# A change to a kernel

A Trainium2 kernel in raw Bass. Each change is traced through the code before it is run; then its result is given, and at the end why.

## The inputs

The reference program's inputs, by name, type and shape:

~~~text
x: float32 [6250, 128]
src: int32 [100000]
dst: int32 [100000]
edge_attr_16: float32 [100000, 16]
L0_gnn_Wq: float32 [128, 128]
L0_gnn_Wk: float32 [128, 128]
L0_gnn_Wv: float32 [128, 128]
L0_gnn_W0: float32 [128, 128]
L0_gnn_ln1_g: float32 [128]
L0_gnn_ln1_b: float32 [128]
L0_gnn_fc1_w: float32 [128, 512]
L0_gnn_fc1_b: float32 [512]
L0_gnn_fc2_w: float32 [512, 128]
L0_gnn_fc2_b: float32 [128]
L0_gnn_ln2_g: float32 [128]
L0_gnn_ln2_b: float32 [128]
L1_gnn_req_emb: float32 [1, 16]
L1_gnn_W1f: float32 [160, 128]
L1_gnn_b1f: float32 [128]
L1_gnn_W2f: float32 [128, 128]
L1_gnn_b2f: float32 [128]
L1_gnn_W1b: float32 [160, 128]
L1_gnn_b1b: float32 [128]
L1_gnn_W2b: float32 [128, 128]
L1_gnn_b2b: float32 [128]
L1_gnn_Wu: float32 [128, 128]
L1_gnn_bu: float32 [128]
L1_gnn_eps: float32 [1]
~~~

## The kernel

This version passes the check below. Parts that the changes do not touch are left out, as marked.

~~~python
from contextlib import ExitStack
import concourse.bass as bass
from concourse import mybir
F32 = mybir.dt.float32
BF16 = mybir.dt.bfloat16
I32 = mybir.dt.int32
ALU = mybir.AluOpType
ACT = mybir.ActivationFunctionType
AX_X = mybir.AxisListType.X
ds = bass.ds
P = 128
N = 6250
D = 128
E = 100000
H = 8
DH = D // H
FF = 512
FC = FF // P
EA = 16
HALF = E // 2
EPS = 1e-5
BIG = 1e30
NT = 125
TILES = N // NT
GRP = 5
GROUPS = TILES // GRP
assert TILES * NT == N and GROUPS * GRP == TILES
G = 4
CH = G * P
VT = 2 * TILES
BASE1 = -(-(HALF + CH) // CH) * CH
END1 = BASE1 + HALF
CP = 32
AW = DH + 1
RW = H * AW
LW = D + 1
U = 6
LAG = 4
TR, TC = 88, 3
TE = TR * TC
ITERS = -(-((E + (CH - 1) * (TILES + 1)) // CH + LAG) // U)
assert ITERS * U + LAG <= TE
MAGIC = 1.5 * 2 ** 23
BASE = 8
EP, EQ = 125, 400
def gnn_kernel(nc, x, src, dst, ea, wq, wk, wv, w0, ln1g, ln1b, fc1w, fc1b, fc2w, fc2b, ln2g, ln2b,
               req, w1f, b1f, w2f, b2f, w1b, b1b, w2b, b2b, wu, bu, eps, out):
    with ExitStack() as ctx:
        def dram(name, shape, dt):
            return nc.dram_tensor(name, shape, dt, kind="Internal").ap()
        def sb(name, shape, dt=F32):
            return ctx.enter_context(nc.sbuf_tensor(name, shape, dt))
        def sem(name):
            return ctx.enter_context(nc.semaphore(name))
# ... lines 55 to 66 left out
        xs = sb("xs", [P, TILES * D])
        ident = sb("ident", [P, P])
# ... lines 69 to 74 left out
        w0_sb = sb("w0_sb", [P, D])
        fc1_sb = sb("fc1_sb", [P, FF])
        fc2_sb = sb("fc2_sb", [P, FC, D])
        fc1b_sb = sb("fc1b_sb", [P, FC])
        rows = sb("rows", [P, 5, D])
        w1x = sb("w1x", [P, 2 * D])
# ... lines 81 to 91 left out
        eps_ln = sb("eps_ln", [P, 1])
# ... lines 93 to 99 left out
        ARENA = 38000
        arena = sb("arena", [P, ARENA])
        top = [0]
        def carve(n, start=None):
            if start is not None:
                top[0] = start
            a = arena[:, top[0]:top[0] + n]
            top[0] += n
            assert top[0] <= ARENA, top[0]
            return a
        PENW = CH + 8
        acc0 = carve((TILES + 1) * RW, 0)
# ... lines 112 to 157 left out
        spos = carve(VT)
        hotv = carve(VT)
        col = carve(8 * TC)
        tbe = carve(16 * 2 + 12)
        av = carve(GRP * D, (TILES + 1) * RW)
        rden = carve(GRP * H)
        nT = carve(GRP * P)
        res = carve(GRP * D)
        h1 = carve(GRP * D)
        h1c = carve(GRP * D)
        ffT = carve(FC * GRP * P)
        stats = carve(GRP * 6)
        mv = carve(GRP * 2)
        sd = carve(GRP)
        rs = carve(GRP)
        yst = carve(GRP * 2 * D)
        acc1 = carve((VT + 1) * LW, 0)
        late = max(top[0], (TILES + 1) * RW + 17000)
        con1 = carve(3 * G * LW, late)
        eaT = carve(2 * P)
        deg3 = carve(GRP * 3)
# ... lines 179 to 182 left out
        dcol1 = carve(U * G)
        idx1 = carve(U * G).bitcast(I32)
        late_end = top[0]
        aT = carve(GRP * P * 3, late_end - (U * G * D + U * CH + 2 * CH + U * P + 2 * U * G))
        degT = carve(GRP * P)
        fin = carve(GRP * D)
        fstats = carve(GRP * 6)
        fmv = carve(GRP * 2)
        fsd = carve(GRP)
        frs = carve(GRP)
        fout = carve(GRP * D)
        fx = carve(3 * GRP * D)
        ps = ctx.enter_context(nc.psum_tensor("ps", [P, 8 * 512], F32))
        def bank(b, n=1):
            return ps[:, b * 512:(b + n) * 512]
        s_zero = sem("s_zero"); s_const = sem("s_const"); s_pool = sem("s_pool")
# ... lines 199 to 207 left out
        l_ix = [sem(f"l_ix{k}") for k in range(U)]
        l_g = [sem(f"l_g{k}") for k in range(U)]
        l_hot = sem("l_hot"); l_kq = sem("l_kq"); l_kt = sem("l_kt"); l_kc = sem("l_kc"); l_prod = sem("l_prod"); l_s = sem("l_s")
        l_scr = sem("l_scr"); l_f = sem("l_f"); l_c = sem("l_c"); l_d = sem("l_d"); l_e = sem("l_e")
        l_pv = sem("l_pv"); l_agg = sem("l_agg"); l_acc = sem("l_acc"); l_over = sem("l_over"); l_dcr = sem("l_dcr"); l_rsc = sem("l_rsc"); l_at = sem("l_at"); m_over = sem("m_over")
        n_a = sem("n_a"); n_aTp = sem("n_aTp"); n_aT = sem("n_aT"); n_emb = sem("n_emb")
        n_var = sem("n_var"); n_sd = sem("n_sd"); n_h1 = sem("n_h1"); n_hTp = sem("n_hTp")
        n_hT = sem("n_hT"); n_f1 = sem("n_f1"); n_f1s = sem("n_f1s"); n_f2 = sem("n_f2")
        n_h1c = sem("n_h1c"); n_x1 = sem("n_x1"); n_x1c = sem("n_x1c"); n_xTp = sem("n_xTp"); n_xT = sem("n_xT")
        n_y = sem("n_y"); n_ys = sem("n_ys"); n_yo = sem("n_yo"); n_yfree = sem("n_yfree")
        m_zero = sem("m_zero"); m_pool = sem("m_pool")
        m_ld = [sem(f"m_ld{k}") for k in range(U)]
        m_ix = [sem(f"m_ix{k}") for k in range(U)]
# ... lines 221 to 224 left out
        f_var = sem("f_var"); f_sd = sem("f_sd"); f_out = sem("f_out"); f_dma = sem("f_dma"); f_free = sem("f_free")
# ... lines 226 to 228 left out
        v3 = lambda a, b: a.rearrange("p (b c) -> p b c", b=b)
        def bases(eng, *pairs):
            for s_, lag in pairs:
                eng.sem_inc(s_, BASE - lag)
        def counter(eng, name, start):
            c = eng.alloc_register(name)
            eng.reg_mov(c, start)
            return c
        def linker(eng, s_):
            made = eng.alloc_register("made")
            eng.reg_mov(made, 0)
            def link(ins, apart=False):
                ins.then_inc(s_, 1)
                eng.reg_add(made, made, 1)
                if apart:
                    eng.wait_ge(s_, 1)
                eng.wait_ge(s_, made)
            return link
        @block.sync
        def _(sp):
            for k, w in enumerate((wq, wk, wv)):
                sp.dma_start(wqkv[:, k * D:(k + 1) * D], w).then_inc(s_w, 16)
            sp.wait_ge(s_zero, 1)
            sp.dma_start(v3(xs[:, :], TILES)[0:NT], x.rearrange("(t p) d -> p t d", p=NT)).then_inc(s_x, 16)
            sp.dma_start(v3(dsti, 2)[0:EP], dst_halves).then_inc(s_dst, 16)
            sp.dma_start(v3(srci, 2)[0:EP], src_halves).then_inc(s_dst, 16)
# ... lines 255 to 353 left out
        def _(pool):
# ... lines 355 to 365 left out
            g.affine_select(out=blockones[:, :], in_=blockones[:, :], compare_op=ALU.is_ge, fill=0.0, base=DH - 1,
                            pattern=[[DH, H]], channel_multiplier=-1).then_inc(s_const, 1)
            g.iota(iota_row[:, :], [[1, P]], base=0, channel_multiplier=0, allow_small_or_imprecise_dtypes=True).then_inc(s_const, 1)
            g.iota(iota_col[:, :], [[0, 1]], base=0, channel_multiplier=1, allow_small_or_imprecise_dtypes=True).then_inc(s_const, 1)
# ... lines 370 to 380 left out
            with pool.Fori(0, GROUPS) as i:
                pool.wait_ge(s_q, i + 1)
                g.tensor_copy(xcp, xs[:, ds(i * (GRP * D), GRP * D)]).then_inc(s_xcp, 1)
            g.memset(arena[:, zero0:zero1 - U * kvw], 0.0).then_inc(s_init, 1)
            pool.wait_ge(s_cnt, 1)
# ... lines 386 to 389 left out
            pool.wait_ge(s_ea, 16 * 10)
            g.memset(acc0, 0.0).then_inc(s_init, 1)
            pool.wait_ge(s_qs, GROUPS + 1)
            pool.wait_ge(s_kvo, 16 * GROUPS)
            g.memset(kv[:, (U - 1) * kvw:], 0.0).then_inc(s_kz, 1)
            g.memset(kv[:, (U - 3) * kvw:(U - 1) * kvw], 0.0).then_inc(s_kz, 1)
# ... lines 396 to 413 left out
            pool.wait_ge(l_over, 3)
            g.memset(con1, 1.0).then_inc(m_pool, 1)
            g.memset(eaT, 1.0).then_inc(m_pool, 1)
            g.memset(deg3, 1.0).then_inc(m_pool, 1)
            g.memset(yg, 0.0).then_inc(m_pool, 1)
            g.memset(arena[:, late + 3 * G * LW + 2 * P + GRP * 3 + U * G * D:late_end], 0.0).then_inc(m_pool, 1)
            pool.sem_inc(n_x1c, 1)
            with pool.Fori(0, GROUPS) as i:
                pool.wait_ge(n_h1, i + 1)
                g.tensor_tensor(v3(h1c, GRP), v3(h1, GRP), rows[:, 2:3, :].to_broadcast([P, GRP, D]), ALU.add).then_inc(n_h1c, 1)
                pool.wait_ge(n_x1, i + 1)
                g.tensor_copy(xs[:, ds(i * (GRP * D), GRP * D)], res).then_inc(n_x1c, 1)
            pool.wait_ge(m_pool, 5)
            pool.wait_ge(n_yo, 32 * GROUPS)
            pool.reg_mov(slot_free, BASE - U + 1)
            pool.reg_mov(landed, 16)
            n1 = pool.value_load(iters_sb[0:1, 1:2], min_val=1, max_val=ITERS)
            yg_s = yg.rearrange("p (u g d) -> p u g d", u=U, g=G)
# ... lines 432 to 442 left out
            with pool.Fori(0, GROUPS) as i:
                pool.wait_ge(f_deg, i + 1)
                g.tensor_copy(fx[:, 2 * GRP * D:], xs[:, ds(i * (GRP * D), GRP * D)]).then_inc(f_x, 1)
        @block.scalar
        def _(act):
            a = nc.scalar
            row = lambda t: t.rearrange("(a n) -> a n", a=1)
            act.dma_start(w0_sb[:, :], w0).then_inc(s_w2, 16)
            act.dma_start(fc1_sb[:, :], fc1w).then_inc(s_w2, 16)
            act.dma_start(fc2_sb[:, :, :], fc2w.rearrange("(c p) d -> p c d", p=P)).then_inc(s_w2, 16)
            act.dma_start(fc1b_sb[:, :], fc1b.rearrange("(c p) -> p c", p=P), allow_slow_non_contiguous=True).then_inc(s_w2, 16)
            for k, t in enumerate((ln1g, ln1b, fc2b, ln2g, ln2b)):
                act.dma_start(rows[:, k, :], row(t).to_broadcast([P, D])).then_inc(s_w2, 16)
            for k, (w, b) in enumerate(((w1f, b1f), (w1b, b1b))):
                act.dma_start(w1x[:, k * D:(k + 1) * D], w[0:D, :]).then_inc(s_w2, 16)
                act.dma_start(w1r[:, k * D:(k + 1) * D], w[D + EA:D + 2 * EA, :]).then_inc(s_w2, 16)
                act.dma_start(b1row[:, k * D:(k + 1) * D], row(b)).then_inc(s_w2, 16)
            for k, w in enumerate((w2f, w2b, wu)):
                act.dma_start(w2wu[:, k * D:(k + 1) * D], w).then_inc(s_w2, 16)
            act.dma_start(burow[:, :], row(bu)).then_inc(s_w2, 16)
            act.dma_start(epsc[:, :], row(eps).to_broadcast([P, 1])).then_inc(s_w2, 16)
            act.wait_ge(s_blk, 3)
            for k, w in enumerate((w1f, w1b)):
# ... lines 466 to 472 left out
            with act.Fori(0, GROUPS) as i:
                act.wait_ge(s_xTp, i + 1)
                a.activation(xT, bank(2, 2)[:, 0:GRP * P], ACT.Copy).then_inc(s_xT, 1)
                act.wait_ge(s_kv, i + 1)
                act.wait_ge(s_kvfree, i + 1)
                a.activation(kvst[:, ds((i % 2) * (GRP * 2 * D), GRP * 2 * D)], bank(4, 4)[:, 0:GRP * 2 * D], ACT.Copy).then_inc(s_kvst, 1)
            act.wait_ge(s_wmm, 1)
            a.activation(w2u[:, 0:2 * D], bank(0)[:, 0:2 * D], ACT.Copy).then_inc(s_wcp, 1)
            act.wait_ge(s_wmm, 2)
            a.activation(w1blk[G * EA:G * EA + 1, :].rearrange("p (k g d) -> p k g d", k=2, g=G),
                         bank(1)[G * EA:G * EA + 1, 0:2 * D].rearrange("p (k d) -> p k d", k=2)[:, :, None, :].to_broadcast([1, 2, G, D]),
                         ACT.Copy).then_inc(s_wcp, 1)
            act.wait_ge(s_wmm, 3)
            a.activation(w2u[:, 0:2 * D], bank(2)[:, 0:2 * D], ACT.Copy).then_inc(s_wcp, 1)
            a.activation(dbu[:, :], bank(3)[0:3, 0:D], ACT.Copy).then_inc(s_wcp, 1)
            act.wait_ge(s_init, 3)
            n0 = act.value_load(iters_sb[0:1, 0:1], min_val=1, max_val=ITERS)
# ... lines 490 to 495 left out
            with act.Fori(0, n0) as i:
                for u in range(U):
                    into = act.value_load(tab_sb[0][0:1, ds(4 * (i * U + u) + 2, 1)], min_val=0, max_val=TILES * RW)
                    act.wait_ge(l_ld[u], landed_)
                    a.activation(dcr, v3(dcol, U)[:, u, :], ACT.Identity, bias=nj[0][:, ds(i * U + (u + LAG), 1)]).then_inc(l_dcr, 1)
                    act.wait_ge(l_kt, now)
                    act.wait_ge(l_prod, last_)
                    a.activation(v3(kts, 2)[:, u % 2, :], bank(2 + u % 2), ACT.Copy).then_inc(l_kc, 1)
                    act.wait_ge(l_agg, last_)
                    kp = keep[:, ds(i * U + u, 1)]
                    a.activation(rsc, bank(6 + (u - 4) % 2)[:, 0:H], ACT.Identity, scale=kp, bias=kp).then_inc(l_rsc, 1)
                    act.wait_ge(l_s, now)
                    a.activation(v3(stk, 2)[0:H, (u - 1) % 2, :], bank(4)[0:H, :], ACT.Copy).then_inc(l_scr, 1)
                    act.wait_ge(l_d, now)
                    dps = bank(5)[:, 0:40]
# ... lines 511 to 515 left out
                    a.activation(acc0[:, ds(into, RW)], v3(cur, 2)[:, u % 2, :], ACT.Copy)
                    act.reg_add(last_, last_, 1)
                    act.reg_add(now, now, 1)
                act.reg_add(landed_, landed_, 48)
            a.activation(mark[:, 2:3], eps_ln[:, :], ACT.Copy).then_inc(l_over, 1)
            act.wait_ge(l_over, 3)
            act.sem_inc(n_ys, 1)
            with act.Fori(0, GROUPS) as i:
                act.wait_ge(n_aTp, i + 1)
                a.activation(nT, bank(0, 2)[:, 0:GRP * P], ACT.Copy).then_inc(n_aT, 1)
                act.wait_ge(n_var, 3 * i + 1)
                a.activation(sd, v3(mv, GRP)[:, :, 1], ACT.Sqrt, bias=eps_ln[:, :]).then_inc(n_sd, 1)
                act.wait_ge(n_hTp, i + 1)
                a.activation(nT, bank(0, 2)[:, 0:GRP * P], ACT.Copy).then_inc(n_hT, 1)
                for c in range(FC):
                    act.wait_ge(n_f1, FC * i + (c + 1))
                    a.activation(v3(ffT, FC)[:, c, :], bank(4 + 2 * (c % 2), 2)[:, 0:GRP * P], ACT.Relu,
                                 bias=fc1b_sb[:, c:c + 1]).then_inc(n_f1s, 1)
                for k in (2, 3):
                    act.wait_ge(n_var, 3 * i + k)
                    a.activation(sd, v3(mv, GRP)[:, :, 1], ACT.Sqrt, bias=eps_ln[:, :]).then_inc(n_sd, 1)
                act.wait_ge(n_xTp, i + 1)
                a.activation(nT, bank(0, 2)[:, 0:GRP * P], ACT.Copy).then_inc(n_xT, 1)
                act.wait_ge(n_y, i + 1)
                act.wait_ge(n_yfree, i + 1)
                a.activation(yst, bank(4, 4)[:, 0:GRP * 2 * D], ACT.Copy).then_inc(n_ys, 1)
            act.wait_ge(m_pool, 5)
            bases(act, (m_eT, 0), (m_con, 1))
            n1 = act.value_load(iters_sb[0:1, 1:2], min_val=1, max_val=ITERS)
            hid_s = v3(hid, 2)
            con1_s = con1.rearrange("p (u g w) -> p u g w", u=3, g=G)
            with act.Fori(0, n1) as i:
                for u in range(U):
                    act.wait_ge(m_eTp, i * U + (u + 1 + BASE))
                    a.activation(v3(eaT, 2)[0:G * EA, u % 2, :], bank(4 * (u % 2))[0:G * EA, 0:P], ACT.Copy).then_inc(m_eT, 1)
                    act.wait_ge(m_hid, i * U + (u - 1 + 1 + BASE))
                    act.wait_ge(m_agg, i * U + (u - 4 + 1 + BASE))
                    a.activation(con1_s[:, (u - 1) % 3, :, 0:D], v3(hid_s[:, (u - 1) % 2, :], G), ACT.Relu).then_inc(m_con, 1)
            a.activation(mark[:, 3:4], eps_ln[:, :], ACT.Copy).then_inc(m_over, 1)
            act.wait_ge(m_over, 3)
            act.sem_inc(f_r, 1)
            with act.Fori(0, GROUPS) as i:
                act.wait_ge(f_deg, i + 1)
                a.activation(v3(fx[:, GRP * D:2 * GRP * D], GRP),
                             v3(acc1[:, ds(i * (GRP * LW) + TILES * LW, GRP * LW)], GRP)[:, :, 0:D], ACT.Copy).then_inc(f_b, 1)
                act.wait_ge(f_tp, i + 2)
                a.activation(aT, bank(0, 6)[:, :].rearrange("p (k n) -> p k n", k=3)[:, :, 0:GRP * P], ACT.Copy)
                a.activation(degT[0:3, :], bank(6, 2)[0:3, 0:GRP * P], ACT.Copy).then_inc(f_t, 1)
                act.wait_ge(f_o, i + 1)
                a.activation(fin, bank(0, 2)[:, 0:GRP * D], ACT.Relu).then_inc(f_r, 1)
                act.wait_ge(f_var, i + 1)
                a.activation(fsd, v3(fmv, GRP)[:, :, 1], ACT.Sqrt, bias=eps_ln[:, :]).then_inc(f_sd, 1)
        @block.tensor
        def _(pe):
            mm = nc.tensor.matmul
            tp = nc.tensor.transpose
            pe.wait_ge(s_const, 8)
            pe.wait_ge(s_bank, 1)
# ... lines 574 to 589 left out
            pe.wait_ge(s_cnt, 1)
            pe.wait_ge(s_kvst, GROUPS + 1)
            mm(bank(7)[:, 0:VT], ones[0:EP, :], cnt[0:EP, 0:VT]).then_inc(s_seg, 1)
            pe.wait_ge(s_w2, 16 * (9 + 6 + 5 + 8 + 3))
            pe.wait_ge(s_blk, 7)
            pe.wait_ge(s_qs, GROUPS + 1)
            for k in range(2):
                last = tp(bank(0)[:, k * D:(k + 1) * D], w2wu[:, k * D:(k + 1) * D], ident[:, :])
# ... lines 598 to 605 left out
            mm(bank(3)[0:3, 0:D], b2col[:, :], w2wu[:, 2 * D:3 * D], start=True, stop=False)
            mm(bank(3)[0:3, 0:D], sel3[:, :], burow[:, :], start=False, stop=True).then_inc(s_wmm, 1)
            pe.wait_ge(s_init, 3)
            pe.wait_ge(s_wcp, 4)
# ... lines 610 to 618 left out
            with pe.Fori(0, n0) as i:
                for u in range(U):
# ... lines 621 to 632 left out
                    pe.wait_ge(l_scr, last_)
                    mm(bank(4)[0:H, :], blockones[:, :], v3(prod, 2)[:, (u - 1) % 2, :]).then_inc(l_s, 1)
                    pe.wait_ge(l_c, now)
                    pe.wait_ge(l_e, last_)
# ... lines 637 to 641 left out
                    mm(dps[0:1, G * H:G * H + H], ucar[0:CP + H, w:w + 1], minus[:, :], start=True, stop=False)
                    mm(dps[0:1, G * H:G * H + H], both[:, 0, 0:1], minus_low[:, :], start=False, stop=True).then_inc(l_d, 1)
                    pe.wait_ge(l_pv, now)
                    pe.wait_ge(l_acc, last_)
# ... lines 646 to 651 left out
                    last.then_inc(l_agg, 1)
                    pe.reg_add(last_, last_, 1)
                    pe.reg_add(now, now, 1)
                pe.reg_add(landed_, landed_, 16 * G)
            mm(bank(1)[0:1, 0:1], ones[:, 0:1], ones[:, 0:1]).then_inc(l_over, 1)
            pe.wait_ge(l_over, 3)
            with pe.Fori(0, GROUPS) as i:
                pe.wait_ge(n_a, i + 1)
                for t in range(GRP):
                    last = tp(bank(0, 2)[:, t * P:(t + 1) * P], av[:, t * D:(t + 1) * D], ident[:, :])
                last.then_inc(n_aTp, 1)
                pe.wait_ge(n_aT, i + 1)
                for t in range(GRP):
                    last = mm(bank(2, 2)[:, t * D:(t + 1) * D], nT[:, t * P:(t + 1) * P], w0_sb[:, :])
                last.then_inc(n_emb, 1)
                pe.wait_ge(n_h1, i + 1)
                for t in range(GRP):
                    last = tp(bank(0, 2)[:, t * P:(t + 1) * P], h1[:, t * D:(t + 1) * D], ident[:, :])
                last.then_inc(n_hTp, 1)
                pe.wait_ge(n_hT, i + 1)
                pe.wait_ge(n_ys, i + 1)
                for c in range(FC):
                    if c >= 2:
                        pe.wait_ge(n_f1s, FC * i + (c - 1))
                    for a0, a1 in ((0, 512), (512, GRP * P)):
                        last = mm(bank(4 + 2 * (c % 2), 2)[:, a0:a1], fc1_sb[:, c * P:(c + 1) * P], nT[:, a0:a1])
                    last.then_inc(n_f1, 1)
                pe.wait_ge(n_f1s, FC * i + FC)
                for t in range(GRP):
                    for c in range(FC):
                        last = mm(bank(2, 2)[:, t * D:(t + 1) * D], v3(ffT, FC)[:, c, t * P:(t + 1) * P], fc2_sb[:, c, :],
                                  start=(c == 0), stop=(c == FC - 1))
                last.then_inc(n_f2, 1)
                pe.wait_ge(n_x1, i + 1)
                for t in range(GRP):
                    last = tp(bank(0, 2)[:, t * P:(t + 1) * P], res[:, t * D:(t + 1) * D], ident[:, :])
                last.then_inc(n_xTp, 1)
                pe.wait_ge(n_xT, i + 1)
                for t in range(GRP):
                    last = mm(bank(4, 4)[:, t * 2 * D:(t + 1) * 2 * D], nT[:, t * P:(t + 1) * P], w1x[:, :])
                last.then_inc(n_y, 1)
            pe.wait_ge(m_pool, 5)
            pe.wait_ge(n_ys, GROUPS + 1)
            bases(pe, (m_eTp, 0), (m_u, 1), (m_agg, 2))
            n1 = pe.value_load(iters_sb[0:1, 1:2], min_val=1, max_val=ITERS)
            con1_s = con1.rearrange("p (u g w) -> p u g w", u=3, g=G)
            hot1 = s1.rearrange("p (u g n) -> p u g n", u=U, g=G)
            with pe.Fori(0, n1) as i:
                for u in range(U):
# ... lines 701 to 703 left out
                    pe.wait_ge(m_eT, i * U + (u - 2 + 1 + BASE))
                    tp(bank(4 * (u % 2))[:, 0:P], v3(eat, U)[:, u, :], ident[:, :]).then_inc(m_eTp, 1)
                    pe.wait_ge(m_eT, i * U + (u - 1 + 1 + BASE))
                    pe.wait_ge(m_hid, i * U + (u - 3 + 1 + BASE))
                    mm(bank(1 + (u - 1) % 2), v3(eaT, 2)[0:G * EA + 1, (u - 1) % 2, :], w1blk[:, ds(way, CH)]).then_inc(m_u, 1)
                    pe.wait_ge(m_con, i * U + (u - 2 + 1 + BASE))
                    pe.wait_ge(m_acc, i * U + (u - 4 + 1 + BASE))
# ... lines 711 to 713 left out
                    last.then_inc(m_agg, 1)
            mm(bank(7)[0:1, 0:1], ones[:, 0:1], ones[:, 0:1]).then_inc(m_over, 1)
            pe.wait_ge(m_over, 3)
            pe.sem_inc(f_tp, 1)
# ... lines 718 to 735 left out
        def _(dve):
            v = nc.vector
            tt, ts = v.tensor_tensor, v.tensor_scalar
            link = linker(dve, s_dv)
            v.memset(xs[96:P, :], 0.0).then_inc(s_zero, 1)
            v.memset(ps[:, :], 0.0).then_inc(s_bank, 1)
            v.memset(w1blk[:, :], 0.0).then_inc(s_blk, 1)
# ... lines 743 to 851 left out
            link(ts(epsc[:, :], epsc[:, :], 1.0, None, ALU.add))
            ts(w2u[:, 2 * D:3 * D], w2wu[:, 2 * D:3 * D], epsc[:, :], None, ALU.mult).then_inc(s_wu, 1)
            dve.wait_ge(s_wu, 1)
            dve.wait_ge(s_init, 3)
# ... lines 856 to 864 left out
            F, SC = v3(fmx, 2), v3(stk, 2)
            con_s, cur_s = v3(contrib, 2), v3(cur, 2)
            with dve.Fori(0, n0) as i:
                for u in range(U):
# ... lines 869 to 872 left out
                    tt(v3(prod, 2)[:, (u - 1) % 2, :].rearrange("d (p g) -> d p g", g=G),
                       bank((u - 1) % 2).rearrange("d (p g) -> d p g", g=G),
                       v3(kts, 2)[:, (u - 1) % 2, :].rearrange("d (g p) -> d p g", g=G), ALU.mult).then_inc(l_prod, 1)
                    w = (u - 2) % 2
                    dve.wait_ge(l_scr, last_)
# ... lines 878 to 890 left out
                    tt(rows_[:, :, :, 0:DH], kv_s[:, (u - 3) % U, :, D:2 * D].rearrange("p g (h w) -> p g h w", h=H),
                       rows_[:, :, :, DH:AW].to_broadcast([P, G, H, DH]), ALU.mult).then_inc(l_pv, 1)
                    dve.wait_ge(l_rsc, last_)
                    dve.wait_ge(l_acc, last_)
                    at = atmp.rearrange("p (h w) -> p h w", h=H)
                    tt(at, cur_s[:, (u + 1) % 2, :].rearrange("p (h w) -> p h w", h=H), rsc[:, :, None].to_broadcast([P, H, AW]), ALU.mult).then_inc(l_at, 1)
                    dve.wait_ge(l_at, last_)
                    tt(cur_s[:, u % 2, :], atmp, bank(6 + (u - 4) % 2)[:, H:H + RW], ALU.add).then_inc(l_acc, 1)
                    dve.reg_add(last_, last_, 1)
                dve.reg_add(landed_, landed_, 48)
            v.memset(mark[:, 0:1], 0.0).then_inc(l_over, 1)
            dve.wait_ge(l_over, 3)
            def normalise(to, t3, var, sdev, got, std_, mv_, sd_, rs_, inc=None):
                for t in range(GRP):
                    last = v.bn_stats(std_[:, t * 6:(t + 1) * 6], t3[:, t, :])
                link(last, apart=True)
                for t in range(GRP):
                    last = v.bn_aggr(mv_[:, 2 * t:2 * t + 2], std_[:, t * 6:(t + 1) * 6])
                last.then_inc(var, 1)
                dve.wait_ge(sdev, got)
                link(v.reciprocal(rs_, sd_))
                for t in range(GRP):
                    last = ts(to[:, t, :], t3[:, t, :], mv_[:, 2 * t:2 * t + 1], rs_[:, t:t + 1], ALU.subtract, ALU.mult)
                return last
            r3, h3, hc3, a4 = v3(res, GRP), v3(h1, GRP), v3(h1c, GRP), av.rearrange("p (t h w) -> p t h w", t=GRP, h=H)
            rowb = lambda k: rows[:, k:k + 1, :].to_broadcast([P, GRP, D])
            rd = rden.rearrange("p (t h) -> p t h", t=GRP)
            with dve.Fori(0, GROUPS) as i:
                sums = acc0[:, ds(i * (GRP * RW), GRP * RW)].rearrange("p (t h w) -> p t h w", t=GRP, h=H)
                xg = v3(xs[:, ds(i * (GRP * D), GRP * D)], GRP)
                link(ts(rd, sums[:, :, :, DH], 1e-9, None, ALU.add))
                link(v.reciprocal(rd, rd))
                tt(a4, sums[:, :, :, 0:DH], rd[:, :, :, None].to_broadcast([P, GRP, H, DH]), ALU.mult).then_inc(n_a, 1)
                dve.wait_ge(n_emb, i + 1)
                dve.wait_ge(n_x1c, i + 1)
                link(tt(r3, xg, v3(bank(2, 2)[:, 0:GRP * D], GRP), ALU.add))
                link(normalise(r3, r3, n_var, n_sd, 3 * i + 1, stats, mv, sd, rs))
                link(tt(r3, r3, rowb(0), ALU.mult))
                tt(h3, r3, rowb(1), ALU.add).then_inc(n_h1, 1)
                dve.wait_ge(n_f2, i + 1)
                dve.wait_ge(n_h1c, i + 1)
                link(tt(r3, hc3, v3(bank(2, 2)[:, 0:GRP * D], GRP), ALU.add))
                link(normalise(r3, r3, n_var, n_sd, 3 * i + 2, stats, mv, sd, rs))
                link(tt(r3, r3, rowb(3), ALU.mult))
                link(tt(r3, r3, rowb(4), ALU.add))
                link(tt(r3, r3, xg, ALU.add))
                normalise(r3, r3, n_var, n_sd, 3 * i + 3, stats, mv, sd, rs).then_inc(n_x1, 1)
            dve.wait_ge(n_y, GROUPS)
            dve.wait_ge(n_x1c, GROUPS + 1)
            dve.wait_ge(n_yo, 32 * GROUPS)
            v.memset(acc1, 0.0).then_inc(m_zero, 1)
            dve.wait_ge(m_zero, 1)
            dve.wait_ge(m_pool, 5)
# ... lines 944 to 946 left out
            with dve.Fori(0, n1) as i:
                for u in range(U):
# ... lines 949 to 960 left out
                    sums = acc1[:, ds(into, LW)]
                    tt(sums, sums, bank(3 + 2 * ((u - 3) % 2))[:, 0:LW], ALU.add).then_inc(m_acc, 1)
            d33, f3, o3 = v3(deg3, GRP), v3(fin, GRP), v3(fout, GRP)
            v.memset(mark[:, 1:2], 0.0).then_inc(m_over, 1)
            dve.wait_ge(m_over, 3)
            with dve.Fori(0, GROUPS) as i:
# ... lines 967 to 969 left out
                    part = v3(acc1[:, ds(i * (GRP * LW) + k * TILES * LW, GRP * LW)], GRP)
                    v.tensor_copy(d33[:, :, k:k + 1], part[:, :, D:LW])
                v.tensor_copy(v3(fx[:, 0:GRP * D], GRP), v3(acc1[:, ds(i * (GRP * LW), GRP * LW)], GRP)[:, :, 0:D]).then_inc(f_deg, 1)
                dve.wait_ge(f_r, i + 2)
                link(tt(f3, f3, xg, ALU.add))
                dve.wait_ge(f_free, i + 1)
                normalise(o3, f3, f_var, f_sd, i + 1, fstats, fmv, fsd, frs).then_inc(f_out, 1)
_INS = ['x', 'src', 'dst', 'edge_attr_16', 'L0_gnn_Wq', 'L0_gnn_Wk', 'L0_gnn_Wv', 'L0_gnn_W0', 'L0_gnn_ln1_g',
        'L0_gnn_ln1_b', 'L0_gnn_fc1_w', 'L0_gnn_fc1_b', 'L0_gnn_fc2_w', 'L0_gnn_fc2_b', 'L0_gnn_ln2_g', 'L0_gnn_ln2_b',
        'L1_gnn_req_emb', 'L1_gnn_W1f', 'L1_gnn_b1f', 'L1_gnn_W2f', 'L1_gnn_b2f', 'L1_gnn_W1b', 'L1_gnn_b1b',
        'L1_gnn_W2b', 'L1_gnn_b2b', 'L1_gnn_Wu', 'L1_gnn_bu', 'L1_gnn_eps']
_OUTS = [((6250, 128), 'float32')]
def kernel(**inputs):
# ... lines 983 to 988 left out
    for name in _INS:
        a = _np.ascontiguousarray(inputs[name])
        arrays[f"in_{name}_dram"] = a
        args.append(nc.dram_tensor(f"in_{name}_dram", a.shape, _mybir.dt.from_np(a.dtype), kind="ExternalInput").ap())
    for i, (shape, dtype) in enumerate(_OUTS):
        dt = _mybir.dt.from_np(_np.dtype(dtype))
        args.append(nc.dram_tensor(f"out_{i}_dram", shape, dt, kind="ExternalOutput").ap())
    gnn_kernel(nc, *args)
    r = _run(nc, [arrays], core_ids=[0])
    got = tuple(r.results[0][f"out_{i}_dram"] for i in range(len(_OUTS)))
    return got[0]
~~~

## The check

Each version is built for the chip and then run in the instruction-level simulator with its race detector on. The run must end, and the outputs must be finite and agree with the reference within bounds. A version can fail by a data race, a semaphore race, a deadlock, NaN or inf, wrong values, a read of memory that it has not written, or a refusal by the build. The simulator fills memory that was never written with NaN and refuses most reads of bytes that still belong to an earlier tile.

## Change 1, to the kernel above

~~~diff
--- before.py
+++ after.py
@@ -161,15 +161,16 @@
         tbe = carve(16 * 2 + 12)
         av = carve(GRP * D, (TILES + 1) * RW)
         rden = carve(GRP * H)
-        nT = carve(GRP * P)
+        nTa = carve(GRP * P)
+        nTh = carve(GRP * P)
+        nTx = carve(GRP * P)
         res = carve(GRP * D)
+        res2 = carve(GRP * D)
         h1 = carve(GRP * D)
         h1c = carve(GRP * D)
         ffT = carve(FC * GRP * P)
-        stats = carve(GRP * 6)
-        mv = carve(GRP * 2)
-        sd = carve(GRP)
-        rs = carve(GRP)
+        norm1 = [carve(n) for n in (GRP * 6, GRP * 2, GRP, GRP)]
+        norm2 = [carve(n) for n in (GRP * 6, GRP * 2, GRP, GRP)]
         yst = carve(GRP * 2 * D)
         acc1 = carve((VT + 1) * LW, 0)
         late = max(top[0], (TILES + 1) * RW + 17000)
@@ -186,10 +187,7 @@
         aT = carve(GRP * P * 3, late_end - (U * G * D + U * CH + 2 * CH + U * P + 2 * U * G))
         degT = carve(GRP * P)
         fin = carve(GRP * D)
-        fstats = carve(GRP * 6)
-        fmv = carve(GRP * 2)
-        fsd = carve(GRP)
-        frs = carve(GRP)
+        norm3 = [carve(n) for n in (GRP * 6, GRP * 2, GRP, GRP)]
         fout = carve(GRP * D)
         fx = carve(3 * GRP * D)
         ps = ctx.enter_context(nc.psum_tensor("ps", [P, 8 * 512], F32))
@@ -211,7 +209,9 @@
         l_scr = sem("l_scr"); l_f = sem("l_f"); l_c = sem("l_c"); l_d = sem("l_d"); l_e = sem("l_e")
         l_pv = sem("l_pv"); l_agg = sem("l_agg"); l_acc = sem("l_acc"); l_over = sem("l_over"); l_dcr = sem("l_dcr"); l_rsc = sem("l_rsc"); l_at = sem("l_at"); m_over = sem("m_over")
         n_a = sem("n_a"); n_aTp = sem("n_aTp"); n_aT = sem("n_aT"); n_emb = sem("n_emb")
-        n_var = sem("n_var"); n_sd = sem("n_sd"); n_h1 = sem("n_h1"); n_hTp = sem("n_hTp")
+        n_v = [sem(f"n_v{k}") for k in range(3)]
+        n_s = [sem(f"n_s{k}") for k in range(3)]
+        n_h1 = sem("n_h1"); n_hTp = sem("n_hTp")
         n_hT = sem("n_hT"); n_f1 = sem("n_f1"); n_f1s = sem("n_f1s"); n_f2 = sem("n_f2")
         n_h1c = sem("n_h1c"); n_x1 = sem("n_x1"); n_x1c = sem("n_x1c"); n_xTp = sem("n_xTp"); n_xT = sem("n_xT")
         n_y = sem("n_y"); n_ys = sem("n_ys"); n_yo = sem("n_yo"); n_yfree = sem("n_yfree")
@@ -234,6 +234,11 @@
             c = eng.alloc_register(name)
             eng.reg_mov(c, start)
             return c
+        def passes(eng, one_pass):
+            one_pass(0, None)
+            with eng.Fori(0, GROUPS - 1) as i:
+                one_pass(i + 1, i)
+            one_pass(None, GROUPS - 1)
         def linker(eng, s_):
             made = eng.alloc_register("made")
             eng.reg_mov(made, 0)
@@ -417,12 +422,15 @@
             g.memset(deg3, 1.0).then_inc(m_pool, 1)
             g.memset(yg, 0.0).then_inc(m_pool, 1)
             g.memset(arena[:, late + 3 * G * LW + 2 * P + GRP * 3 + U * G * D:late_end], 0.0).then_inc(m_pool, 1)
+            def pool_pass(new, old):
+                if new is not None:
+                    pool.wait_ge(n_h1, new + 1)
+                    g.tensor_tensor(v3(h1c, GRP), v3(h1, GRP), rows[:, 2:3, :].to_broadcast([P, GRP, D]), ALU.add).then_inc(n_h1c, 1)
+                if old is not None:
+                    pool.wait_ge(n_x1, old + 1)
+                    g.tensor_copy(xs[:, ds(old * (GRP * D), GRP * D)], res2).then_inc(n_x1c, 1)
             pool.sem_inc(n_x1c, 1)
-            with pool.Fori(0, GROUPS) as i:
-                pool.wait_ge(n_h1, i + 1)
-                g.tensor_tensor(v3(h1c, GRP), v3(h1, GRP), rows[:, 2:3, :].to_broadcast([P, GRP, D]), ALU.add).then_inc(n_h1c, 1)
-                pool.wait_ge(n_x1, i + 1)
-                g.tensor_copy(xs[:, ds(i * (GRP * D), GRP * D)], res).then_inc(n_x1c, 1)
+            passes(pool, pool_pass)
             pool.wait_ge(m_pool, 5)
             pool.wait_ge(n_yo, 32 * GROUPS)
             pool.reg_mov(slot_free, BASE - U + 1)
@@ -519,26 +527,38 @@
                 act.reg_add(landed_, landed_, 48)
             a.activation(mark[:, 2:3], eps_ln[:, :], ACT.Copy).then_inc(l_over, 1)
             act.wait_ge(l_over, 3)
+            def sqrt(k, at, norm):
+                act.wait_ge(n_v[k], at + 1)
+                a.activation(norm[2], v3(norm[1], GRP)[:, :, 1], ACT.Sqrt, bias=eps_ln[:, :]).then_inc(n_s[k], 1)
+            def relu(new, c):
+                act.wait_ge(n_f1, new * FC + (c + 1))
+                a.activation(v3(ffT, FC)[:, c, :], bank(4 + 2 * (c % 2), 2)[:, 0:GRP * P], ACT.Relu,
+                             bias=fc1b_sb[:, c:c + 1]).then_inc(n_f1s, 1)
+            def act_pass(new, old):
+                if new is not None:
+                    act.wait_ge(n_aTp, new + 1)
+                    a.activation(nTa, bank(0, 2)[:, 0:GRP * P], ACT.Copy).then_inc(n_aT, 1)
+                if old is not None:
+                    sqrt(1, old, norm2)
+                if new is not None:
+                    sqrt(0, new, norm1)
+                    act.wait_ge(n_hTp, new + 1)
+                    a.activation(nTh, bank(0, 2)[:, 0:GRP * P], ACT.Copy).then_inc(n_hT, 1)
+                    relu(new, 0)
+                    relu(new, 1)
+                if old is not None:
+                    sqrt(2, old, norm2)
+                if new is not None:
+                    relu(new, 2)
+                    relu(new, 3)
+                if old is not None:
+                    act.wait_ge(n_xTp, old + 2)
+                    a.activation(nTx, bank(0, 2)[:, 0:GRP * P], ACT.Copy).then_inc(n_xT, 1)
+                    act.wait_ge(n_y, old + 1)
+                    act.wait_ge(n_yfree, old + 1)
+                    a.activation(yst, bank(4, 3)[:, 0:GRP * 2 * D], ACT.Copy).then_inc(n_ys, 1)
             act.sem_inc(n_ys, 1)
-            with act.Fori(0, GROUPS) as i:
-                act.wait_ge(n_aTp, i + 1)
-                a.activation(nT, bank(0, 2)[:, 0:GRP * P], ACT.Copy).then_inc(n_aT, 1)
-                act.wait_ge(n_var, 3 * i + 1)
-                a.activation(sd, v3(mv, GRP)[:, :, 1], ACT.Sqrt, bias=eps_ln[:, :]).then_inc(n_sd, 1)
-                act.wait_ge(n_hTp, i + 1)
-                a.activation(nT, bank(0, 2)[:, 0:GRP * P], ACT.Copy).then_inc(n_hT, 1)
-                for c in range(FC):
-                    act.wait_ge(n_f1, FC * i + (c + 1))
-                    a.activation(v3(ffT, FC)[:, c, :], bank(4 + 2 * (c % 2), 2)[:, 0:GRP * P], ACT.Relu,
-                                 bias=fc1b_sb[:, c:c + 1]).then_inc(n_f1s, 1)
-                for k in (2, 3):
-                    act.wait_ge(n_var, 3 * i + k)
-                    a.activation(sd, v3(mv, GRP)[:, :, 1], ACT.Sqrt, bias=eps_ln[:, :]).then_inc(n_sd, 1)
-                act.wait_ge(n_xTp, i + 1)
-                a.activation(nT, bank(0, 2)[:, 0:GRP * P], ACT.Copy).then_inc(n_xT, 1)
-                act.wait_ge(n_y, i + 1)
-                act.wait_ge(n_yfree, i + 1)
-                a.activation(yst, bank(4, 4)[:, 0:GRP * 2 * D], ACT.Copy).then_inc(n_ys, 1)
+            passes(act, act_pass)
             act.wait_ge(m_pool, 5)
             bases(act, (m_eT, 0), (m_con, 1))
             n1 = act.value_load(iters_sb[0:1, 1:2], min_val=1, max_val=ITERS)
@@ -564,7 +584,7 @@
                 act.wait_ge(f_o, i + 1)
                 a.activation(fin, bank(0, 2)[:, 0:GRP * D], ACT.Relu).then_inc(f_r, 1)
                 act.wait_ge(f_var, i + 1)
-                a.activation(fsd, v3(fmv, GRP)[:, :, 1], ACT.Sqrt, bias=eps_ln[:, :]).then_inc(f_sd, 1)
+                a.activation(norm3[2], v3(norm3[1], GRP)[:, :, 1], ACT.Sqrt, bias=eps_ln[:, :]).then_inc(f_sd, 1)
         @block.tensor
         def _(pe):
             mm = nc.tensor.matmul
@@ -655,41 +675,45 @@
                 pe.reg_add(landed_, landed_, 16 * G)
             mm(bank(1)[0:1, 0:1], ones[:, 0:1], ones[:, 0:1]).then_inc(l_over, 1)
             pe.wait_ge(l_over, 3)
-            with pe.Fori(0, GROUPS) as i:
-                pe.wait_ge(n_a, i + 1)
+            def transposes(src, done):
                 for t in range(GRP):
-                    last = tp(bank(0, 2)[:, t * P:(t + 1) * P], av[:, t * D:(t + 1) * D], ident[:, :])
-                last.then_inc(n_aTp, 1)
-                pe.wait_ge(n_aT, i + 1)
-                for t in range(GRP):
-                    last = mm(bank(2, 2)[:, t * D:(t + 1) * D], nT[:, t * P:(t + 1) * P], w0_sb[:, :])
-                last.then_inc(n_emb, 1)
-                pe.wait_ge(n_h1, i + 1)
-                for t in range(GRP):
-                    last = tp(bank(0, 2)[:, t * P:(t + 1) * P], h1[:, t * D:(t + 1) * D], ident[:, :])
-                last.then_inc(n_hTp, 1)
-                pe.wait_ge(n_hT, i + 1)
-                pe.wait_ge(n_ys, i + 1)
-                for c in range(FC):
-                    if c >= 2:
-                        pe.wait_ge(n_f1s, FC * i + (c - 1))
-                    for a0, a1 in ((0, 512), (512, GRP * P)):
-                        last = mm(bank(4 + 2 * (c % 2), 2)[:, a0:a1], fc1_sb[:, c * P:(c + 1) * P], nT[:, a0:a1])
-                    last.then_inc(n_f1, 1)
-                pe.wait_ge(n_f1s, FC * i + FC)
-                for t in range(GRP):
+                    last = tp(bank(0, 2)[:, t * P:(t + 1) * P], src[:, t * D:(t + 1) * D], ident[:, :])
+                last.then_inc(done, 1)
+            def pe_pass(new, old):
+                if new is not None:
+                    pe.wait_ge(n_a, new + 1)
+                    transposes(av, n_aTp)
+                    pe.wait_ge(n_aT, new + 1)
+                    for t in range(GRP):
+                        last = mm(bank(0, 2)[:, t * D:(t + 1) * D], nTa[:, t * P:(t + 1) * P], w0_sb[:, :])
+                    last.then_inc(n_emb, 1)
+                    pe.wait_ge(n_h1, new + 1)
+                    transposes(h1, n_hTp)
+                    pe.wait_ge(n_hT, new + 1)
+                    pe.wait_ge(n_ys, new if old is not None else 1)
                     for c in range(FC):
-                        last = mm(bank(2, 2)[:, t * D:(t + 1) * D], v3(ffT, FC)[:, c, t * P:(t + 1) * P], fc2_sb[:, c, :],
-                                  start=(c == 0), stop=(c == FC - 1))
-                last.then_inc(n_f2, 1)
-                pe.wait_ge(n_x1, i + 1)
-                for t in range(GRP):
-                    last = tp(bank(0, 2)[:, t * P:(t + 1) * P], res[:, t * D:(t + 1) * D], ident[:, :])
-                last.then_inc(n_xTp, 1)
-                pe.wait_ge(n_xT, i + 1)
-                for t in range(GRP):
-                    last = mm(bank(4, 4)[:, t * 2 * D:(t + 1) * 2 * D], nT[:, t * P:(t + 1) * P], w1x[:, :])
-                last.then_inc(n_y, 1)
+                        if c >= 2:
+                            pe.wait_ge(n_f1s, new * FC + (c - 1))
+                        for a0, a1 in ((0, 512), (512, GRP * P)):
+                            last = mm(bank(4 + 2 * (c % 2), 2)[:, a0:a1], fc1_sb[:, c * P:(c + 1) * P], nTh[:, a0:a1])
+                        last.then_inc(n_f1, 1)
+                    pe.wait_ge(n_f1s, new * FC + FC)
+                    if old is not None:
+                        pe.wait_ge(n_v[1], old + 1)
+                    for t in range(GRP):
+                        for c in range(FC):
+                            last = mm(bank(2, 2)[:, t * D:(t + 1) * D], v3(ffT, FC)[:, c, t * P:(t + 1) * P], fc2_sb[:, c, :],
+                                      start=(c == 0), stop=(c == FC - 1))
+                    last.then_inc(n_f2, 1)
+                if old is not None:
+                    pe.wait_ge(n_x1, old + 1)
+                    transposes(res2, n_xTp)
+                    pe.wait_ge(n_xT, old + 1)
+                    for t in range(GRP):
+                        last = mm(bank(4, 3)[:, t * 2 * D:(t + 1) * 2 * D], nTx[:, t * P:(t + 1) * P], w1x[:, :])
+                    last.then_inc(n_y, 1)
+            pe.sem_inc(n_xTp, 1)
+            passes(pe, pe_pass)
             pe.wait_ge(m_pool, 5)
             pe.wait_ge(n_ys, GROUPS + 1)
             bases(pe, (m_eTp, 0), (m_u, 1), (m_agg, 2))
@@ -900,41 +924,53 @@
                 dve.reg_add(landed_, landed_, 48)
             v.memset(mark[:, 0:1], 0.0).then_inc(l_over, 1)
             dve.wait_ge(l_over, 3)
-            def normalise(to, t3, var, sdev, got, std_, mv_, sd_, rs_, inc=None):
+            def statistics(t3, var, norm):
                 for t in range(GRP):
-                    last = v.bn_stats(std_[:, t * 6:(t + 1) * 6], t3[:, t, :])
+                    last = v.bn_stats(norm[0][:, t * 6:(t + 1) * 6], t3[:, t, :])
                 link(last, apart=True)
                 for t in range(GRP):
-                    last = v.bn_aggr(mv_[:, 2 * t:2 * t + 2], std_[:, t * 6:(t + 1) * 6])
+                    last = v.bn_aggr(norm[1][:, 2 * t:2 * t + 2], norm[0][:, t * 6:(t + 1) * 6])
                 last.then_inc(var, 1)
-                dve.wait_ge(sdev, got)
-                link(v.reciprocal(rs_, sd_))
+            def normalise(to, t3, norm):
+                link(v.reciprocal(norm[3], norm[2]))
                 for t in range(GRP):
-                    last = ts(to[:, t, :], t3[:, t, :], mv_[:, 2 * t:2 * t + 1], rs_[:, t:t + 1], ALU.subtract, ALU.mult)
+                    last = ts(to[:, t, :], t3[:, t, :], norm[1][:, 2 * t:2 * t + 1], norm[3][:, t:t + 1], ALU.subtract, ALU.mult)
                 return last
-            r3, h3, hc3, a4 = v3(res, GRP), v3(h1, GRP), v3(h1c, GRP), av.rearrange("p (t h w) -> p t h w", t=GRP, h=H)
+            r3, q3, h3, hc3, a4 = v3(res, GRP), v3(res2, GRP), v3(h1, GRP), v3(h1c, GRP), av.rearrange("p (t h w) -> p t h w", t=GRP, h=H)
             rowb = lambda k: rows[:, k:k + 1, :].to_broadcast([P, GRP, D])
             rd = rden.rearrange("p (t h) -> p t h", t=GRP)
-            with dve.Fori(0, GROUPS) as i:
-                sums = acc0[:, ds(i * (GRP * RW), GRP * RW)].rearrange("p (t h w) -> p t h w", t=GRP, h=H)
-                xg = v3(xs[:, ds(i * (GRP * D), GRP * D)], GRP)
-                link(ts(rd, sums[:, :, :, DH], 1e-9, None, ALU.add))
-                link(v.reciprocal(rd, rd))
-                tt(a4, sums[:, :, :, 0:DH], rd[:, :, :, None].to_broadcast([P, GRP, H, DH]), ALU.mult).then_inc(n_a, 1)
-                dve.wait_ge(n_emb, i + 1)
-                dve.wait_ge(n_x1c, i + 1)
-                link(tt(r3, xg, v3(bank(2, 2)[:, 0:GRP * D], GRP), ALU.add))
-                link(normalise(r3, r3, n_var, n_sd, 3 * i + 1, stats, mv, sd, rs))
-                link(tt(r3, r3, rowb(0), ALU.mult))
-                tt(h3, r3, rowb(1), ALU.add).then_inc(n_h1, 1)
-                dve.wait_ge(n_f2, i + 1)
-                dve.wait_ge(n_h1c, i + 1)
-                link(tt(r3, hc3, v3(bank(2, 2)[:, 0:GRP * D], GRP), ALU.add))
-                link(normalise(r3, r3, n_var, n_sd, 3 * i + 2, stats, mv, sd, rs))
-                link(tt(r3, r3, rowb(3), ALU.mult))
-                link(tt(r3, r3, rowb(4), ALU.add))
-                link(tt(r3, r3, xg, ALU.add))
-                normalise(r3, r3, n_var, n_sd, 3 * i + 3, stats, mv, sd, rs).then_inc(n_x1, 1)
+            def dve_pass(new, old):
+                xg = lambda at: v3(xs[:, ds(at * (GRP * D), GRP * D)], GRP)
+                if new is not None:
+                    sums = acc0[:, ds(new * (GRP * RW), GRP * RW)].rearrange("p (t h w) -> p t h w", t=GRP, h=H)
+                    link(ts(rd, sums[:, :, :, DH], 1e-9, None, ALU.add))
+                    link(v.reciprocal(rd, rd))
+                    tt(a4, sums[:, :, :, 0:DH], rd[:, :, :, None].to_broadcast([P, GRP, H, DH]), ALU.mult).then_inc(n_a, 1)
+                if old is not None:
+                    dve.wait_ge(n_f2, old + 1)
+                    dve.wait_ge(n_h1c, old + 1)
+                    dve.wait_ge(n_x1c, old + 1)
+                    dve.wait_ge(n_xTp, old + 1)
+                    link(tt(q3, hc3, v3(bank(2, 2)[:, 0:GRP * D], GRP), ALU.add))
+                    statistics(q3, n_v[1], norm2)
+                if new is not None:
+                    dve.wait_ge(n_emb, new + 1)
+                    link(tt(r3, xg(new), v3(bank(0, 2)[:, 0:GRP * D], GRP), ALU.add))
+                    statistics(r3, n_v[0], norm1)
+                    dve.wait_ge(n_s[0], new + 1)
+                    link(normalise(r3, r3, norm1))
+                    link(tt(r3, r3, rowb(0), ALU.mult))
+                    tt(h3, r3, rowb(1), ALU.add).then_inc(n_h1, 1)
+                if old is not None:
+                    dve.wait_ge(n_s[1], old + 1)
+                    link(normalise(q3, q3, norm2))
+                    link(tt(q3, q3, rowb(3), ALU.mult))
+                    link(tt(q3, q3, rowb(4), ALU.add))
+                    link(tt(q3, q3, xg(old), ALU.add))
+                    statistics(q3, n_v[2], norm2)
+                    dve.wait_ge(n_s[2], old + 1)
+                    normalise(q3, q3, norm2).then_inc(n_x1, 1)
+            passes(dve, dve_pass)
             dve.wait_ge(n_y, GROUPS)
             dve.wait_ge(n_x1c, GROUPS + 1)
             dve.wait_ge(n_yo, 32 * GROUPS)
@@ -973,7 +1009,9 @@
                 dve.wait_ge(f_r, i + 2)
                 link(tt(f3, f3, xg, ALU.add))
                 dve.wait_ge(f_free, i + 1)
-                normalise(o3, f3, f_var, f_sd, i + 1, fstats, fmv, fsd, frs).then_inc(f_out, 1)
+                statistics(f3, f_var, norm3)
+                dve.wait_ge(f_sd, i + 1)
+                normalise(o3, f3, norm3).then_inc(f_out, 1)
 _INS = ['x', 'src', 'dst', 'edge_attr_16', 'L0_gnn_Wq', 'L0_gnn_Wk', 'L0_gnn_Wv', 'L0_gnn_W0', 'L0_gnn_ln1_g',
         'L0_gnn_ln1_b', 'L0_gnn_fc1_w', 'L0_gnn_fc1_b', 'L0_gnn_fc2_w', 'L0_gnn_fc2_b', 'L0_gnn_ln2_g', 'L0_gnn_ln2_b',
         'L1_gnn_req_emb', 'L1_gnn_W1f', 'L1_gnn_b1f', 'L1_gnn_W2f', 'L1_gnn_b2f', 'L1_gnn_W1b', 'L1_gnn_b1b',
~~~

### Trace

1. The hunks, in order.
   - Carves: `nT` becomes `nTa/nTh/nTx`; `res2` is new; `stats/mv/sd/rs` become `norm1`, `norm2`.
   - The final-phase `fstats..frs` become `norm3`.
   - `n_var`, `n_sd` become `n_v[3]`, `n_s[3]`.
   - `passes` runs (0,None), (i+1,i) for nine trips, (None,9).
   - Pool: `h1c` for new, `res2` to `xs` for old.
   - Scalar: three square roots, four relus, three `nT*` copies, `yst` from banks 4-6.
   - Tensor: the embedding matmul moves from banks 2-3 to 0-1; fc2 stays in 2-3; `n_xTp` gets an initial increment.
   - Vector: `q3` (`res2`) handles old, `r3` new; `statistics` is split from `normalise`.
   - Final phase: `norm3`, with an explicit `f_sd` wait.

2. Layout. `av` starts at 51*136 = 6936. Then `rden` 7576, `nTa` 7616, `nTh` 8256, `nTx` 8896, `res` 9536, `res2` 10176, `h1` 10816, `h1c` 11456, `ffT` 12096-14656, norms to 14756, `yst` to 16036. `acc1` is 101*129 = 13029 from 0, and `late` = max(13029, 23936) = 23936, unchanged. Pool's early memsets of `con1`, `eaT`, `deg3` begin at 23936, past `yst`. `norm3` has sizes 30, 10, 5, 5, the same offsets as before.

3. Does the memset of `acc1` hit live buffers now that it covers `nTx`, `res2` and part of `ffT`? It follows `n_y` 10 (after the last read of `nTx`), `n_x1c` 11 (last Pool copy) and `n_yo`. Closed.

4. Deadlock, pass (0,None). Vector gives `n_a`=1; tensor transposes; scalar copies `nTa`; `n_emb`=1. Vector computes `r3`, `n_v[0]`=1, waits `n_s[0]` 1, then `n_h1`=1. Tensor transposes `h1`, waits `n_ys` 1 (scalar's `act.sem_inc(n_ys, 1)`), then fc1. c=2 waits `n_f1s` 1, supplied by relu 0. fc2 gives `n_f2`=1.

5. Pass (1,0). Vector issues `n_a`=2, then waits `n_f2` 1, `n_h1c` 1, `n_x1c` 1 and `n_xTp` 1; the last two come from the initial increments. `n_v[1]`=1 follows, then `n_emb` 2, which needs only scalar's `nTa` copy, placed ahead of `sqrt(1, old, norm2)`. Scalar then meets `n_v[1]`, `n_v[0]`, in the order vector produces them. Relu 0 and 1 need fc1, which needs `n_h1` 2; vector gives that before waiting `n_s[1]`, already issued. `sqrt(2)` sits between relu 1 and relu 2: could it hold relu 2 while tensor holds vector? Vector reaches `n_v[2]` without any tensor wait, so no cycle. Tensor then waits `n_x1` 1, transposes to `n_xTp`=2, which scalar expects (`old + 2`).

6. Middle (5,4) and last. At (5,4), `n_xTp` and `n_x1c` must reach 5: 1 plus olds 0..3. `n_ys` must reach 5: 1 plus olds 0..3, all copied. At (None,9): `n_f2` 10, `n_h1c` 10, `n_x1c` 10, `n_xTp` 10 all reached; scalar waits `n_xTp` 11 and `n_y` 10. Totals fit later waits of `n_ys` 11 and `n_x1c` 11. The sync queue's `n_yfree`/`n_yo` lines are left out, but the counts scalar gives and consumes per group are unchanged.

7. Banks 0-1. Transposed `av` is read under `n_aT` before the embedding matmul overwrites it. Vector reads the embedding before `n_h1`, on which the `h1` transposes wait. `n_hT` precedes the `res2` transposes, and `n_xT` precedes the next pass. Four writers, each ordered.

8. Banks 2-3: could fc2 of group i overwrite what vector still reads for i-1? `pe.wait_ge(n_v[1], old + 1)` follows the linked `tt(q3, hc3, ...)`. This read now overlaps tensor work only in other banks.

9. Banks 4-7. w1x writes t*256: two tiles in bank 4, two in 5, one in 6; 1280 of 1536 columns, none crossing a bank. fc1 of the next pass waits `n_ys` for the old copy, and w1x follows `n_f1s` at FC. In the last pass there is no fc1, hence no `n_ys` wait: can w1x for group 9 meet scalar reading y of 8? Tensor waits `n_xT` 10, raised by a scalar activation queued after that `yst` copy. The Trainium skill states ScalarE's queue is strict FIFO, and here the increment is attached to the later engine instruction, so the copy precedes it.

10. SBUF reuse. `res2`: vector rewrites it after `n_x1c` and `n_xTp`, covering Pool's and tensor's reads. `h1`: rewritten after `n_h1c` old+1 and `n_f2` old+1; the latter follows the `h1` transposes. `h1c`: Pool writes the new group after `n_h1` new+1, which follows vector's linked read of the old. `av`: vector had waited `n_emb` of the prior group. `nTa`, `nTh`, `nTx`: each rewrite waits for a transpose count later in tensor order than the old reads. `ffT`: relu waits `n_f1`, after previous fc2 matmuls.

11. Vector dependencies. The Trainium skill warns that a same-engine read-after-write needs a semaphore. `bn_stats` to `bn_aggr` is linked; `mv` to `normalise` is covered by the scalar round trip, `n_s[k]`; reciprocal and each in-place step are linked. `norm2` for the third normalisation is rewritten after a linked chain; for the next pass, `n_x1c` follows `n_x1`. Different `norm1`/`norm2` keep the interleaved statistics apart. The unlinked `h3` and final `normalise` are followed through `n_f2` and `n_x1c`.

12. Values. `q3` uses `h1c` (h1 plus row 2) plus fc2, then rows 3, 4 and `xg(old)`, then the third normalisation, as before. `xs` of the old group is replaced only after `n_x1`. Each new buffer is written in full before reading: `nT*` by copies, `res2` by `tt`.

13. Names. The final loop uses `xg`, formerly also assigned in the node loop and now local to `dve_pass`. Its definition there would lie in lines 967 to 969, left out. The final loop indexes its own `i`, so a group view must be formed inside it for correct rows; nothing printed contradicts that. Other users of `n_var` or `sd` are all replaced where printed. Four more semaphores are a small growth.

14. No printed line yields a fault. The riskiest access is vector's overwrite of `res2` for the next group while tensor and Pool may read it; `dve.wait_ge(n_xTp, old + 1)` and the `n_x1c` wait close it. The remaining doubt is the unseen `xg` definition. The forecast is that the version passes.

Verdict before the run: it passes the check (chance of passing: 88 in 100).

### Result

The version passed the check.

## Why change 1 passed

A near version failed with a data race:

~~~text
RaceCondition: Single-core race (core 0)
WRITE(arena) without proper synchronization with prior op READ(arena) which is PE instruction #4137, but this WRITE is only synchronized with PE instructions through #4136.
Prior Instruction I-2153 :  PE Matmult wait:S[n_x1]>=R[PE_tmp_2109] out=[dt.float32@ps_set:[[4096, 128], [1, 128]]] in=[dt.float32@ident_set:[[128, 128], [1, 128]], dt.float32@arena_set+10176:[[38000, 128], [1, 128]]] start_tensor_calc=True stop_tensor_calc=True is_transpose=True tile_size=(128, 128) tile_position=(0, 0) 
[cut]
~~~

From that version to this one:

~~~diff
--- before.py
+++ after.py
@@ -553,5 +553,5 @@
                     relu(new, 3)
                 if old is not None:
-                    act.wait_ge(n_xTp, old + 1)
+                    act.wait_ge(n_xTp, old + 2)
                     a.activation(nTx, bank(0, 2)[:, 0:GRP * P], ACT.Copy).then_inc(n_xT, 1)
                     act.wait_ge(n_y, old + 1)
@@ -713,4 +713,5 @@
                         last = mm(bank(4, 3)[:, t * 2 * D:(t + 1) * 2 * D], nTx[:, t * P:(t + 1) * P], w1x[:, :])
                     last.then_inc(n_y, 1)
+            pe.sem_inc(n_xTp, 1)
             passes(pe, pe_pass)
             pe.wait_ge(m_pool, 5)
@@ -950,4 +951,5 @@
                     dve.wait_ge(n_h1c, old + 1)
                     dve.wait_ge(n_x1c, old + 1)
+                    dve.wait_ge(n_xTp, old + 1)
                     link(tt(q3, hc3, v3(bank(2, 2)[:, 0:GRP * D], GRP), ALU.add))
                     statistics(q3, n_v[1], norm2)
~~~

The easiest place to break is `res2`. Its group `old` is read by tensor's `transposes(res2, n_xTp)`. In the next pass vector rewrites it with `link(tt(q3, hc3, ...))`. The deciding rule comes from the code: vector must know that those transposes are complete, and here it can learn that from the tensor increment attached to the last of them.

The other waits do not give that. `n_x1c` only shows that Pool copied `res2` into `xs`. `n_f2` is too early, because `pe_pass` issues fc2 of `new` before the transposes of `old`. `dve.wait_ge(n_xTp, old + 1)` closes it. With the initial `pe.sem_inc(n_xTp, 1)`, a value of `old + 1` means that groups 0 to `old - 1` are transposed, so trip `old` = 0 passes at once. Scalar's wait moves to `old + 2` to still mean its own group.

The near version lacks the two added lines, and its scalar wait is for `old + 1`. Its message names PE instruction #4137, a transpose reading `arena_set+10176`, which is `res2` (9536 + 640), waiting on `n_x1`. The write is synchronised only through #4136, likely the last fc2 matmul, seen through `n_f2`. The writing instruction is cut off; likely it is the `q3` add.

On a chip. No chip run of this version is shown, and a pass in the simulator leaves that open.

The trace in hindsight. The forecast was right. Step 10 decided it: it pairs the rewrite of `res2` with both `n_x1c` (Pool) and `n_xTp` (tensor), and step 14 names that access as the riskiest, which is the pair in the near version's message. Steps 5 and 6 count the shifted `n_xTp` correctly: waits of 1, 5 and 10 on vector, 11 on scalar at the end. Step 13 rested on left-out lines for the final loop's `xg`, and step 6 on the unseen `n_yfree`/`n_yo` lines; the pass settles both for the simulator.

To carry over. When a loop is software-pipelined across passes, check each reused buffer against every engine that reads it, and confirm that each awaited count comes after that engine's last read in its own order. When a base increment is added to a semaphore, recount all of its waits.
